# A change to a kernel

A Trainium2 kernel in raw Bass. Each change is traced through the code before it is run; then its result is given, and at the end why.

## The inputs

From the reference program:

~~~python
kernel_name = 'mk_gnn_preln_d4_gnn_r16_1c521f'
~~~

The reference program's inputs, by name, type and shape:

~~~text
x: float32 [3125, 256]
src: int32 [103125]
dst: int32 [103125]
edge_attr_18: float32 [103125, 18]
edge_attr_64: float32 [103125, 64]
edge_type_8: int32 [103125]
edge_weight: float32 [103125]
L0_gnn_Wqkv: float32 [256, 512]
L0_gnn_bqkv: float32 [512]
L0_gnn_Wk_rpe: float32 [18, 128]
L0_gnn_bk_rpe: float32 [128]
L0_gnn_Wq_rpe: float32 [18, 128]
L0_gnn_bq_rpe: float32 [128]
L1_gnn_Wq: float32 [256, 256]
L1_gnn_bq: float32 [256]
L1_gnn_Wk: float32 [256, 256]
L1_gnn_bk: float32 [256]
L1_gnn_Wv: float32 [256, 256]
L1_gnn_bv: float32 [256]
L1_gnn_We: float32 [64, 32]
L1_gnn_be: float32 [32]
L1_gnn_Wo: float32 [256, 256]
L1_gnn_bo: float32 [256]
L1_gnn_ln1_g: float32 [256]
L1_gnn_ln1_b: float32 [256]
L1_gnn_ln2_g: float32 [256]
L1_gnn_ln2_b: float32 [256]
L1_gnn_W1: float32 [256, 1024]
L1_gnn_b1: float32 [1024]
L1_gnn_W2: float32 [1024, 256]
L1_gnn_b2: float32 [256]
L1_gnn_alpha: float32 [1]
L1_gnn_beta: float32 [1]
L2_gnn_weight: float32 [8, 256, 256]
L2_gnn_gamma: float32 [256]
L2_gnn_beta: float32 [256]
L3_gnn_W: float32 [256, 256]
L3_gnn_attn_l: float32 [4, 64]
L3_gnn_attn_r: float32 [4, 64]
L3_gnn_bias: float32 [256]
~~~

## The kernel

This version passes the check below. Parts that the changes do not touch are left out, as marked.

~~~python
from contextlib import ExitStack, contextmanager
import concourse.bass as bass
from concourse import mybir
F32 = mybir.dt.float32
BF16 = mybir.dt.bfloat16
I32 = mybir.dt.int32
ALU = mybir.AluOpType
ACT = mybir.ActivationFunctionType
AX_X = mybir.AxisListType.X
P = 128
N, DIM, E = 3125, 256, 103125
BN = P - 2
NB = -(-N // BN)
# ... lines 14 to 22 left out
PAIRS = G // 2
# ... lines 24 to 39 left out
LN_EPS = 1e-5
class Order:
    def __init__(self, label, attrs, width, **words):
        self.label, self.attrs, self.width, self.words = label, attrs, width, words
class Layer:
    def __init__(self, kind, heads, order, q_width, koff):
        self.kind, self.heads, self.order = kind, heads, order
        self.q_width, self.koff = q_width, koff
        self.msg_width = DIM + heads
        self.out_width = DIM + 2 * heads
@contextmanager
def phase(nc, label):
    sems = []
    with ExitStack() as ctx:
        class Ph:
            @staticmethod
            def sbuf(name, shape, dt=F32):
                return ctx.enter_context(nc.sbuf_tensor(f"{label}_{name}", shape, dt))
            @staticmethod
            def sem(name):
                s = nc.alloc_semaphore(f"{label}_{name}")
                sems.append(s)
                return s
            @staticmethod
            def block():
                return nc.Block()
        yield Ph
        nc.clear_and_free_semaphores(sems)
        nc.all_engine_barrier()
def bc(ap, n):
    return ap.unsqueeze(len(ap.shape)).to_broadcast([*ap.shape, n])
def repeated(eng, count):
    yield 0
    with eng.Fori(1, count) as step:
        yield step
def build_constants(nc, C):
    with phase(nc, "const") as ph:
        pool_step = ph.sem("pool_step")
        with ph.block() as block:
            @block.gpsimd
            def _(pool):
                n = [0]
                def link(ins):
                    n[0] += 1
                    ins.then_inc(pool_step, 1)
                    pool.wait_ge(pool_step, n[0])
                for ident in (C.ident, C.ident_b):
                    link(pool.memset(ident[:], 0.0))
                    link(pool.affine_select(out=ident[:], in_=ident[:], compare_op=ALU.not_equal, fill=1.0,
                                            base=0, pattern=[[-1, P]], channel_multiplier=1))
                for tri, sign in ((C.lower, 1), (C.upper, -1)):
                    link(pool.memset(tri[:], 1.0))
                    link(pool.affine_select(out=tri[:], in_=tri[:], compare_op=ALU.is_gt, fill=0.0,
                                            base=0, pattern=[[-sign, P]], channel_multiplier=sign))
                link(pool.memset(C.to_next[:], 0.0))
                link(pool.affine_select(out=C.to_next[:], in_=C.to_next[:], compare_op=ALU.not_equal, fill=1.0,
                                        base=1, pattern=[[-1, P]], channel_multiplier=1))
                link(pool.affine_select(out=C.to_next[:], in_=C.to_next[:], compare_op=ALU.not_equal, fill=-1.0,
                                        base=0, pattern=[[-1, P]], channel_multiplier=1))
                link(pool.memset(C.ones[:], 1.0))
                link(pool.memset(C.zeros_b[:], 0.0))
                link(pool.iota(C.iota_i[:], pattern=[[1, P]], base=0, channel_multiplier=0))
                link(pool.tensor_copy(C.iota[:], C.iota_i[:]))
                link(pool.tensor_copy(C.iota_b[:], C.iota[:]))
                for odd in range(2):
                    link(pool.tensor_copy(C.columns[:, odd, :], C.iota[:]))
                for i in range(2):
                    link(pool.memset(C.columns[:, 1, BN + i:BN + i + 1], float(BN + 1 - i)))
                link(pool.iota(C.iota_i[:, 0:1], pattern=[[0, 1]], base=0, channel_multiplier=-1))
                link(pool.tensor_copy(C.minus_p[:], C.iota_i[:, 0:1]))
                link(pool.memset(C.far_blank[:, 0:DIM + MOST_HEADS], 0.0))
                link(pool.memset(C.far_blank[:, DIM + MOST_HEADS:DIM + 2 * MOST_HEADS], -BIG))
                for order in C.orders:
                    link(pool.memset(order.blank[:], 0.0))
                    for word, value in (("seg", BLANK_SEG), ("lo", BLANK_LO)):
                        link(pool.memset(order.blank[:, :, order.words[word]:order.words[word] + 1], value))
class EdgeKeys:
    def __init__(self, order, key, other):
        self.order, self.key, self.other = order, key, other
def sort_all(nc, C, A, x, by_src, by_dst, projected, kv0, q0):
    ps = C.psum
    ROUND = 4
    ROUNDS = ISTEPS // ROUND
    IOTA, SPARE, TABLE = 7, 1, 6
    PAIRS_OF_ROUNDS = ISTEPS // (2 * ROUND)
    LAST_ROUND = ISTEPS - PAIRS_OF_ROUNDS * 2 * ROUND
    H = projected.shape[1]
    FA = A["edge_attr_64"].shape[1]
    HALF = G // 2
    KV = kv0.shape[1]
    QW = q0.shape[2]
    QSCALE = 8 ** -0.5
    def at(j, b):
        return lambda k, o: j * (ROUND * k) + (b * k + o)
    def turn_of(j, b):
        return j * (ROUND // 2) + b // 2
    def opening(j, b, n):
        return isinstance(j, int) and j * ROUND + b < n
    def steps(eng, body):
        for j in repeated(eng, ROUNDS):
            for b in range(ROUND):
                body(j, b, (j, b + 1) if b + 1 < ROUND else (j + 1, 0), False)
        body(ROUNDS, 0, None, True)
    def fill_blank(eng, order):
        eng.dma_start(order.rec[0:EP].rearrange("(s p c) w -> p s (c w)", p=P, c=G),
                      order.blank[:].rearrange("p c w -> p (c w)").unsqueeze(1).to_broadcast([P, STEPS, G * order.width])
                      ).then_inc(order.blanked, 16)
    def rows_main(dram):
        return dram[0:MAIN * P, :].rearrange("(p j) a -> p j a", j=MAIN)
    def rows_rest(dram):
        return dram[MAIN * P:MAIN * P + RCOL * P, :].rearrange("(g p) a -> p g a", p=P)
    with phase(nc, "sort") as ph:
        src_i, dst_i, type_i = (ph.sbuf(name, [P, TI], I32) for name in ("src_i", "dst_i", "type_i"))
        weight = ph.sbuf("weight", [P, TI])
        rel_i = ph.sbuf("rel_i", [P, TI], I32)
        hi_i = ph.sbuf("hi_i", [P, TI], I32)
        lo_i = ph.sbuf("lo_i", [P, TI], I32)
        keys_of = (EdgeKeys(by_src, src_i, dst_i), EdgeKeys(by_dst, dst_i, src_i))
        for K in keys_of:
            name = K.order.label
            K.hi_b, K.lo_b = ph.sbuf(f"{name}_hi", [P, TI], BF16), ph.sbuf(f"{name}_lo", [P, TI], BF16)
            K.seg = ph.sbuf(f"{name}_seg", [P, TI])
            K.rec = ph.sbuf(f"{name}_rec", [P, ROUND, G, K.order.width])
            K.seg_prev, K.seg_head = ph.sbuf(f"{name}_prev", [P, TB]), ph.sbuf(f"{name}_head", [P, TB])
        hot_hi = ph.sbuf("hot_hi", [P, 2, HALF, P, 2], BF16)
        hot_lo = ph.sbuf("hot_lo", [P, 2, HALF, P, 2], BF16)
        hot_hi_t = ph.sbuf("hot_hi_t", [P, 2, G, P])
        hist = ph.sbuf("hist", [NB, P])
        cum = ph.sbuf("cum", [NB, P])
        full_i = ph.sbuf("full_i", [NB, 2], I32)
        room = ph.sbuf("room", [NB, 1])
        before_row = ph.sbuf("before_row", [NB, 1])
        end_row = ph.sbuf("end_row", [NB, 1])
        duo_i = ph.sbuf("duo_i", [NB, T // 2], I32)
        duo_f = ph.sbuf("duo_f", [NB, T // 2])
        behind = ph.sbuf("behind", [NB, T // 2])
        duo_at = ph.sbuf("duo_at", [1, T // 2])
        duo_hi = ph.sbuf("duo_hi", [1, STEPS])
        duo_lo = ph.sbuf("duo_lo", [1, STEPS])
        starts = ph.sbuf("starts", [NB, P])
        table = ph.sbuf("table", [P, 2, P])
        junk = ph.sbuf("junk", [P, G, 3 * P], BF16)
        earlier = ph.sbuf("earlier", [P, 2, P], BF16)
        base = ph.sbuf("base", [P, 2, G])
        rank = ph.sbuf("rank", [P, 2, G])
        pos_i = ph.sbuf("pos_i", [P, ROUND, G], I32)
        key_cur = ph.sbuf("key_cur", [P, 2, G])
        halves = ph.sbuf("halves", [P, 2, G, 2], BF16)
        ident_hi = ph.sbuf("ident_hi", [P, P], BF16)
        next_hi = ph.sbuf("next_hi", [P, 2, HALF, NB, 2], BF16)
        next_lo = ph.sbuf("next_lo", [P, 2, HALF, P, 2], BF16)
        round_hi = ph.sbuf("round_hi", [P, 2, ROUND, HALF, NB, 2], BF16)
        round_lo = ph.sbuf("round_lo", [P, 2, ROUND, HALF, P, 2], BF16)
        iota_twice = ph.sbuf("iota_twice", [P, P, 2], BF16)
        feat = ph.sbuf("feat", [P, ROUND, G, FA])
        feat_t = ph.sbuf("feat_t", [P, 2, HALF, P])
        feat_out = ph.sbuf("feat_out", [P, 2, G, H])
        duo_w = ph.sbuf("duo_w", [P, 2 * H])
        stats = ph.sbuf("stats", [P, 6])
        moments = ph.sbuf("moments", [P, 2])
        root = ph.sbuf("root", [P, 3])
        shift = ph.sbuf("shift", [P, 1])
        cur = ph.sbuf("cur", [P, DIM])
        cur_t = ph.sbuf("cur_t", [P, 2, P])
        qkv_w = ph.sbuf("qkv_w", [P, 2, QW + KV])
        qkv_b = ph.sbuf("qkv_b", [P, QW + KV])
        kv_row = ph.sbuf("kv_row", [P, KV])
# ... lines 207 to 282 left out
        def lay_out(dve, O, counts, done):
            dve.wait_ge(sums, 4 * done + 1)
            link(dve, dve.tensor_copy(hist[:], counts))
            link(dve, dve.tensor_tensor_scan(cum[:], C.ones[0:NB, :], hist[:], 0.0, ALU.mult, ALU.add))
            link(dve, dve.tensor_scalar(full_i[:, 0:1], cum[:, P - 1:P], float(DUO - 1), None, ALU.add))
            link(dve, dve.tensor_scalar(full_i[:, 1:2], full_i[:, 0:1], 8, None, ALU.arith_shift_right))
            dve.tensor_scalar(room[:], full_i[:, 1:2], float(DUO), None, ALU.mult).then_inc(starts_ready, 1)
            dve.wait_ge(starts_ready, 3 * done + 1)
            dve.wait_ge(sums, 4 * done + 2)
            link(dve, dve.tensor_copy(before_row[:], ps[0:NB, 1, 0:1]))
            dve.scalar_tensor_tensor(out=starts[:], in0=cum[:], scalar=before_row[:], in1=hist[:],
                                     op0=ALU.add, op1=ALU.subtract).then_inc(starts_ready, 1)
            link(dve, dve.tensor_tensor(end_row[:], before_row[:], room[:], ALU.add))
            dve.tensor_scalar(behind[:], duo_f[:], end_row[:], None, ALU.is_ge).then_inc(starts_ready, 1)
            dve.wait_ge(sums, 4 * done + 4)
            dve.tensor_scalar(O.has_edges[:], ps[:, 2, 0:NB], 0.0, None, ALU.is_gt)
            link(dve, dve.tensor_scalar(duo_at[:], ps[0:1, 3, 0:T // 2], float(NB - 1), None, ALU.min))
            duo = duo_at[:].rearrange("o (s m) -> o m s", m=PAIRS)
            link(dve, dve.scalar_tensor_tensor(out=duo_hi[:], in0=duo[:, 3], scalar=32.0, in1=duo[:, 2], op0=ALU.mult, op1=ALU.add))
            link(dve, dve.scalar_tensor_tensor(out=duo_lo[:], in0=duo[:, 1], scalar=32.0, in1=duo[:, 0], op0=ALU.mult, op1=ALU.add))
            dve.scalar_tensor_tensor(out=O.duo_block[:], in0=duo_hi[:], scalar=1024.0, in1=duo_lo[:], op0=ALU.mult, op1=ALU.add)
# ... lines 304 to 309 left out
        with ph.block() as block:
# ... lines 311 to 316 left out
            def _(dve):
# ... lines 318 to 338 left out
                lay_out(dve, by_src, ps[0:NB, 0, 0:P], 0)
# ... lines 340 to 348 left out
            def _(pe):
                pe.matmul(ps[0:NB, 0, 0:P], C.zeros_b[:, 0:NB], C.zeros_b[:], start=True, stop=False,
                          skip_group_check=True)
                def count(ready, r, steps_in):
                    pe.wait_ge(hist_ready, ready)
                    for b in range(steps_in):
                        for c in range(G):
                            last = pe.matmul(ps[0:NB, 0, 0:P], round_hi[:, r, b, c // 2, :, c % 2], round_lo[:, r, b, c // 2, :, c % 2],
                                             start=False, stop=False, skip_group_check=True)
# ... lines 358 to 363 left out
                pe.matmul(ps[0:NB, 0, 0:P], C.zeros_b[:, 0:NB], C.zeros_b[:], start=False, stop=True,
                          skip_group_check=True).then_inc(sums, 1)
                lay_out_sums(pe, 0)
        def scatter(K, attr_dram, words, beside):
# ... lines 368 to 387 left out
            with ph.block() as block:
                @block.sync
                def _(sp):
                    def body(j, b, ahead, tail):
# ... lines 392 to 402 left out
                        beside.sync(sp, j, b, tail)
                    steps(sp, body)
                    beside.sync_end(sp)
                @block.gpsimd
                def _(pool):
                    pool.wait_ge(O.blanked, 16)
                    def body(j, b, ahead, tail):
                        pool.wait_ge(words_ready, at(j, b)(1, 1))
                        pool.wait_ge(attrs_in[b // 2], j * 16 + (32 if tail else 16))
                        for d in range(PAIRS):
                            pool.wait_ge(pos_ready, at(j, b)(PAIRS, d + 1))
# ... lines 414 to 417 left out
                    steps(pool, body)
                    for b in range(ROUND):
                        pool.wait_ge(scattered[b], (ROUNDS + (b == 0)) * P)
                @block.scalar
                def _(act):
                    act.copy(table[0:NB, 0, :], starts[:]).then_inc(table_ready, 1)
                    beside.scalar_start(act)
                    def keys(j, b):
                        u, cols = b % 2, bass.ds(at(j, b)(G, 0), G)
                        act.copy(key_cur[:, u, :], K.key[:, cols])
                        act.copy(halves[:, u, :, 0], K.hi_b[:, cols])
                        act.copy(halves[:, u, :, 1], K.lo_b[:, cols]).then_inc(seg_ready, 1)
                    def turn(j, b, h):
                        act.wait_ge(turned, at(j, b)(2, h + 1))
                        act.copy(hot_hi_t[0:NB, b % 2, 4 * h:4 * h + 4, :], ps[0:NB, 0, :].rearrange("k (c e) -> k c e", c=4)
                                 ).then_inc(turned_copied, 1)
                    def record_words(j, b):
                        cols = bass.ds(at(j, b)(G, 0), G)
                        act.wait_ge(scattered[b], j * P)
                        act.sem_inc(words_begun, 1)
                        for w, src, whole in words:
                            last = act.copy((reci if whole else rec)[:, b, :, O.words[w]], src[:, cols])
                        last.then_inc(words_ready, 1)
                    keys(0, 0)
                    turn(0, 0, 0)
                    turn(0, 0, 1)
                    record_words(0, 0)
                    def body(j, b, ahead, tail):
                        n = at(j, b)
                        for d in range(PAIRS):
                            act.wait_ge(table_moved, n(PAIRS, d + 1))
                            act.wait_ge(looked_up, n(G, 2 * d))
                            act.copy(table[0:NB, (d + 1) % 2, :], ps[0:NB, TABLE, 0:P]).then_inc(table_ready, 1)
                            if ahead and d == 0:
                                if not opening(j, b, 1):
                                    act.wait_ge(pos_ready, n(PAIRS, 0))
                                keys(*ahead)
                            if ahead and d in (1, 2):
                                turn(*ahead, d - 1)
                            beside.scalar(act, j, b, d, tail)
                        if ahead:
                            record_words(*ahead)
                    steps(act, body)
                    beside.scalar_end(act)
                @block.vector
                def _(dve):
                    def one_hots(j, b):
                        position_ones(dve, K, hot_hi[:, b % 2, :, 0:NB, :], hot_lo[:, b % 2], bass.ds(at(j, b)(G, 0), G), hot_ready)
                    one_hots(0, 0)
                    def positions(j, b, d):
                        n, u, pair = at(j, b), b % 2, slice(2 * d, 2 * d + 2)
                        if d == 0:
                            dve.wait_ge(scattered[b], j * P)
                        dve.wait_ge(ranked, n(2, d // 2 + 1))
                        for i in range(2):
                            dve.wait_ge(row_used[i], n(4, d + 1))
                        dve.tensor_tensor(pos_i[:, b, pair], base[:, u, pair], rank[:, u, pair], ALU.add).then_inc(pos_ready, 1)
                    def body(j, b, ahead, tail):
                        n, u = at(j, b), b % 2
                        for h in range(2):
                            dve.wait_ge(keys_ready, n(2, h + 1))
                            for c in range(4 * h, 4 * h + 4):
                                first, mates = (0, P) if c % 2 else (1, 0)
                                end = P * (c % 4) + P
                                last = dve.scalar_tensor_tensor(out=junk[:, c, 0:P + mates].rearrange("p (t e) -> p t e", e=P),
                                                                in0=ps[:, 4 + h, end - P - mates:end].rearrange("p (t e) -> p t e", e=P),
                                                                scalar=key_cur[:, u, c:c + 1], in1=earlier[:, first:2, :],
                                                                op0=ALU.is_equal, op1=ALU.mult, accum_out=rank[:, u, c:c + 1])
                            last.then_inc(ranked, 1)
                            for c in range(4 * h, 4 * h + 4):
                                dve.wait_ge(looked_up, n(G, c + 1))
                                dve.scalar_tensor_tensor(out=junk[:, c, 2 * P:3 * P], in0=ps[:, 2 + c % 2, 0:P], scalar=1.0,
                                                         in1=hot_lo[:, u, c // 2, :, c % 2], op0=ALU.mult, op1=ALU.mult,
                                                         accum_out=base[:, u, c:c + 1]).then_inc(row_used[c % 2], 1)
                                if c % 4 >= 2:
                                    positions(j, b, c // 4 * 2 + c % 4 - 2)
                                if c == 1 and ahead:
                                    one_hots(*ahead)
                        beside.vector(dve, j, b, tail)
                    steps(dve, body)
                    beside.vector_end(dve)
                @block.tensor
                def _(pe):
                    pe.matmul(ps[:, TABLE, P:2 * P], C.zeros_b[:], C.zeros_b[:], start=True, stop=False, skip_group_check=True)
                    pe.matmul(ps[:, TABLE, 0:P], C.zeros_b[:], C.zeros_b[:], start=True, stop=False, skip_group_check=True)
                    pe.matmul(ps[0:NB, TABLE, 0:P], C.ident[0:NB, 0:NB], starts[:], start=False, stop=False, skip_group_check=True)
                    beside.tensor_start(pe)
                    def turn(j, b, h):
                        pe.wait_ge(hot_ready, at(j, b)(2, 2))
                        if not opening(j, b, 1) or h:
                            pe.wait_ge(turned_copied, at(j, b)(2, h))
                        for c in range(4):
                            last = pe.matmul(ps[:, 0, P * c:P * c + P], hot_hi[:, b % 2, 2 * h + c // 2, :, c % 2], C.ident_b[:],
                                             start=True, stop=True)
                        last.then_inc(turned, 1)
                    def keys(j, b, h, first=False):
                        pe.wait_ge(seg_ready, at(j, b)(1, 1))
                        if not first:
                            pe.wait_ge(ranked, at(j, b)(2, h) - 1)
                        for c in range(4):
                            for i, rows in enumerate((ident_hi, C.ident_b)):
                                last = pe.matmul(ps[:, 4 + h, P * c:P * c + P], halves[:, b % 2, 4 * h + c, i:i + 1].to_broadcast([P, P]),
                                                 rows[:], start=(i == 0), stop=(i == 1))
                        last.then_inc(keys_ready, 1)
                    turn(0, 0, 0)
                    turn(0, 0, 1)
                    keys(0, 0, 0, True)
                    keys(0, 0, 1, True)
                    def body(j, b, ahead, tail):
                        n, u = at(j, b), b % 2
# ... lines 528 to 535 stand in the diff
                            last.then_inc(table_moved, 1)
                            for c in (2 * d, 2 * d + 1):
                                pe.wait_ge(row_used[c % 2], n(4, c // 2))
                                pe.matmul(ps[:, 2 + c % 2, 0:P], hot_hi_t[:, u, c, :], table[:, d % 2, :],
                                          start=True, stop=True).then_inc(looked_up, 1)
                            if ahead and d in (1, 2):
                                turn(*ahead, d - 1)
# ... lines 543 to 548 stand in the diff
        next_ready = ph.sem("next_ready")
        next_used = ph.sem("next_used")
        class FirstPass:
            @staticmethod
            def sync(sp, j, b, tail):
                if not opening(j, b, ROUND):
                    sp.wait_ge(feat_turned, at(j, b)(1, 1) - ROUND)
                if not tail:
                    sp.dma_start(feat[:, b], rows_main(feat_dram)[:, bass.ds(at(j, b)(G, 0), G), :]).then_inc(feat_in[b], 16)
                else:
                    sp.dma_start(feat[:, b, 0:RCOL, :], rows_rest(feat_dram)).then_inc(feat_in[b], 16)
                    sp.dma_start(feat[0:RLAST, b, RCOL, :], feat_dram[E - RLAST:E, :]).then_inc(feat_last, 16)
            @staticmethod
            def sync_end(sp):
                pass
            @staticmethod
            def vector(dve, j, b, tail):
                u = b % 2
                if not opening(j, b, 2):
                    dve.wait_ge(next_used, at(j, b)(1, 0) - 1)
                position_ones(dve, keys_of[1], next_hi[:, u], next_lo[:, u], bass.ds(at(j, b)(G, 0), G), next_ready)
            @staticmethod
            def vector_end(dve):
                pass
            @staticmethod
            def tensor_start(pe):
                pe.wait_ge(duo_in, 32)
            @staticmethod
            def count(pe, u, tiles):
                for c in tiles:
                    last = pe.matmul(ps[0:NB, TABLE, P:2 * P], next_hi[:, u, c // 2, :, c % 2], next_lo[:, u, c // 2, :, c % 2],
                                     start=False, stop=False, skip_group_check=True)
                return last
            @classmethod
            def tensor_count(cls, pe, j, b):
                if opening(j, b, 1):
                    return
                pe.wait_ge(next_ready, at(j, b)(2, 0))
                cls.count(pe, (b + 1) % 2, range(G)).then_inc(next_used, 1)
            @staticmethod
            def multiply(pe, j, b):
                pe.wait_ge(feat_taken, at(j, b)(1, 1))
                for i in range(HALF):
                    last = pe.matmul(ps[:, SPARE, 2 * H * i:2 * H * i + 2 * H], feat_t[:, b % 2, i, :], duo_w[:], start=True, stop=True)
                last.then_inc(feat_made, 1)
            @classmethod
            def tensor(cls, pe, j, b, d, tail):
                if d == 0 and not opening(j, b, 1):
                    cls.multiply(pe, *((j, b - 1) if b else (j - 1, ROUND - 1)))
                if d == 2:
                    if tail:
                        pe.wait_ge(feat_last, 16)
                    pe.wait_ge(feat_in[b], j * 16 + 16)
                    if not opening(j, b, 1):
                        pe.wait_ge(feat_staged, at(j, b)(1, 0))
                    for i in range(HALF):
                        last = pe.transpose(ps[:, SPARE, P * i:P * i + P], feat[:, b, 2 * i:2 * i + 2, :].rearrange("p c a -> p (c a)"),
                                            C.ident[:])
                    last.then_inc(feat_turned, 1)
            @classmethod
            def tensor_end(cls, pe):
                cls.multiply(pe, ROUNDS, 0)
                pe.wait_ge(next_ready, 2 * ISTEPS)
                cls.count(pe, (ISTEPS + 1) % 2, range(G))
                pe.matmul(ps[0:NB, TABLE, P:2 * P], C.zeros_b[:, 0:NB], C.zeros_b[:], start=False, stop=True,
                          skip_group_check=True).then_inc(sums, 1)
            @staticmethod
            def scalar_start(act):
                fill_blank(act, by_dst)
            @staticmethod
            def stage(act, j, b):
                act.wait_ge(feat_made, at(j, b)(1, 1))
                act.wait_ge(feat_stored[b % 2], turn_of(j, b) * 16)
                act.copy(feat_out[:, b % 2], ps[:, SPARE, 0:HALF * 2 * H].rearrange("p (c w) -> p c w", c=G)).then_inc(feat_staged, 1)
            @classmethod
            def scalar(cls, act, j, b, d, tail):
                last = None if opening(j, b, 1) else ((j, b - 1) if b else (j - 1, ROUND - 1))
                if d == 1 and last:
                    cls.stage(act, *last)
                if d == 2 and last:
                    act.wait_ge(feat_staged, at(*last)(1, 1))
                    act.dma_start(rows_main(projected)[:, bass.ds(at(*last)(G, 0), G), :], feat_out[:, last[1] % 2]
                                  ).then_inc(feat_stored[last[1] % 2], 16)
                if d == 3:
                    act.wait_ge(feat_turned, at(j, b)(1, 1))
                    act.copy(feat_t[:, b % 2], ps[:, SPARE, :].rearrange("p (i e) -> p i e", i=HALF)).then_inc(feat_taken, 1)
            @classmethod
            def scalar_end(cls, act):
                cls.stage(act, ROUNDS, 0)
                act.wait_ge(feat_staged, ISTEPS)
                act.dma_start(rows_rest(projected), feat_out[:, 0, 0:RCOL, :]).then_inc(feat_stored[0], 16)
                act.dma_start(projected[E - RLAST:E, :], feat_out[0:RLAST, 0, RCOL, :]).then_inc(feat_stored[0], 16)
                act.wait_ge(feat_stored[0], (ISTEPS // 2 + 2) * 16)
                act.wait_ge(feat_stored[1], ISTEPS // 2 * 16)
                for heads, far in C.far_tables:
                    lead = MOST_HEADS - heads
                    act.dma_start(far[0:FAR_ROWS].rearrange("(p c) w -> p c w", p=P),
                                  C.far_blank[:, lead:lead + DIM + 2 * heads].unsqueeze(1).to_broadcast([P, FAR_ROWS // P, DIM + 2 * heads])
                                  ).then_inc(C.far_blanked, 16)
        scatter(keys_of[0], A["edge_attr_18"], [("seg", keys_of[0].seg, False), ("lo", keys_of[0].lo_b, False), ("idx", dst_i, True)], FirstPass)
        with ph.block() as block:
            @block.vector
            def _(dve):
                lay_out(dve, by_dst, ps[0:NB, TABLE, P:2 * P], 1)
                dve.wait_ge(weights_in, 32)
                dve.wait_ge(x_in, 32)
                dve.tensor_scalar(qkv_b[:, 0:QW], qkv_b[:, 0:QW], QSCALE, None, ALU.mult)
            @block.tensor
            def _(pe):
                lay_out_sums(pe, 1)
        moments_ready = ph.sem("moments_ready")
        moments_begun = ph.sem("moments_begun")
        root_done = ph.sem("root_done")
        shift_ready = ph.sem("shift_ready")
        cur_ready = ph.sem("cur_ready")
        cur_turned = ph.sem("cur_turned")
        cur_copied = ph.sem("cur_copied")
        qkv_done = ph.sem("qkv_done")
        qkv_staged = ph.sem("qkv_staged")
        kv_stored = ph.sem("kv_stored")
        stores_begun = ph.sem("stores_begun")
        class SecondPass:
            @staticmethod
            def store(sp, j):
                sp.wait_ge(qkv_staged, j * 2 + 2)
                sp.sem_inc(stores_begun, 1)
                sp.dma_start(kv0[bass.ds(j * BN, BN), :], kv_row[0:BN, :]).then_inc(kv_stored, 16)
            @classmethod
            def sync(cls, sp, j, b, tail):
                if b == 1 and not opening(j, b, ROUND):
                    cls.store(sp, j - 1)
            @classmethod
            def sync_end(cls, sp):
                cls.store(sp, ROUNDS - 1)
                sp.wait_ge(kv_stored, ROUNDS * 16)
            @staticmethod
            def vector(dve, j, b, tail):
                if tail:
                    return
                if b == 0:
                    block_x = x[:, bass.ds(j, 1), :].rearrange("p o w -> p (o w)")
                    dve.bn_stats(out=stats[:], in_=block_x).then_inc(moments_ready, 1)
                    dve.wait_ge(moments_ready, j * 3 + 1)
                    dve.sem_inc(moments_begun, 1)
                    dve.bn_aggr(out=moments[:], in_=stats[:]).then_inc(moments_ready, 1)
                    dve.wait_ge(moments_ready, j * 3 + 2)
                    dve.tensor_scalar(root[:, 0:1], moments[:, 1:2], LN_EPS, None, ALU.add).then_inc(moments_ready, 1)
                if b == 1:
                    dve.wait_ge(root_done, j + 1)
                    dve.reciprocal(root[:, 2:3], root[:, 1:2]).then_inc(shift_ready, 1)
                    dve.wait_ge(shift_ready, j * 2 + 1)
                    dve.scalar_tensor_tensor(out=shift[:], in0=moments[:, 0:1], scalar=-1.0, in1=root[:, 2:3],
                                             op0=ALU.mult, op1=ALU.mult).then_inc(shift_ready, 1)
                if b == 3:
                    dve.wait_ge(qkv_done, j + 1)
                    dve.wait_ge(kv_stored, j * 16)
                    dve.scalar_tensor_tensor(out=q0[:, bass.ds(j, 1), :].rearrange("p o w -> p (o w)"), in0=ps[:, SPARE, 0:QW], scalar=QSCALE,
                                             in1=qkv_b[:, 0:QW], op0=ALU.mult, op1=ALU.add).then_inc(qkv_staged, 1)
                    dve.tensor_tensor(kv_row[:], ps[:, SPARE, QW:QW + KV], qkv_b[:, QW:QW + KV], ALU.add).then_inc(qkv_staged, 1)
            @staticmethod
            def vector_end(dve):
                pass
            @staticmethod
            def tensor_start(pe):
                pass
            @staticmethod
            def tensor_count(pe, j, b):
                pass
            @staticmethod
            def tensor(pe, j, b, d, tail):
                if tail or b != 2:
                    return
                if d == 0:
                    pe.wait_ge(cur_ready, j + 1)
                    pe.wait_ge(qkv_staged, j * 2)
                    for k in range(2):
                        last = pe.transpose(ps[:, SPARE, P * k:P * k + P], cur[:, P * k:P * k + P], C.ident[:])
                    last.then_inc(cur_turned, 1)
                if d == 2:
                    pe.wait_ge(cur_copied, j + 1)
                    for k in range(2):
                        last = pe.matmul(ps[:, SPARE, 0:QW + KV], cur_t[:, k, :], qkv_w[:, k, :], start=(k == 0), stop=(k == 1))
                    last.then_inc(qkv_done, 1)
            @staticmethod
            def tensor_end(pe):
                pass
            @staticmethod
# ... lines 736 to 738 left out
            def scalar(act, j, b, d, tail):
# ... lines 740 to 748 left out
                if b == 2 and d == 1:
                    act.wait_ge(cur_turned, j + 1)
                    act.copy(cur_t[:], ps[:, SPARE, 0:2 * P].rearrange("p (k e) -> p k e", k=2)).then_inc(cur_copied, 1)
# ... lines 752 to 759 left out
        with ph.block() as block:
            @block.sync
            def _(sp):
                with nc.allow_non_contiguous_dma(reason="one word per tile"):
                    for i, K in enumerate(keys_of):
                        O = K.order
# ... lines 766 to 793 left out
def make_constants(nc, ctx):
    def sb(name, shape, dt=F32):
        return ctx.enter_context(nc.sbuf_tensor(name, shape, dt))
    C = Consts()
    C.psum = ctx.enter_context(nc.psum_tensor("banks", [P, 8, 512], F32))
    C.ident, C.ident_b = sb("ident", [P, P]), sb("ident_b", [P, P], BF16)
    C.lower, C.upper = sb("lower", [P, P]), sb("upper", [P, P])
    C.ones, C.to_next = sb("ones", [P, P]), sb("to_next", [P, P])
    C.zeros_b = sb("zeros_b", [P, P], BF16)
    C.iota, C.iota_i, C.iota_b = sb("iota", [P, P]), sb("iota_i", [P, P], I32), sb("iota_b", [P, P], BF16)
    C.columns, C.minus_p = sb("columns", [P, 2, P]), sb("minus_p", [P, 1])
    C.far_blank = sb("far_blank", [P, DIM + 2 * MOST_HEADS])
    C.far_blanked = nc.alloc_semaphore("far_blanked")
    return C
def make_order(nc, ctx, label, attrs, width, **words):
    def sb(name, shape, dt=F32):
        return ctx.enter_context(nc.sbuf_tensor(f"{label}_{name}", shape, dt))
    O = Order(label, attrs, width, **words)
    O.rec = nc.dram_tensor(f"{label}_records", (EP, width), F32, kind="Internal").ap()
# ... lines 813 to 816 left out
    O.blanked = nc.alloc_semaphore(f"{label}_blanked")
    return O
def blocks_of(eng, O, j, b, bufs):
    word = eng.value_load(O.duo_block[0:1, bass.ds(j * bufs + b, 1)])
    return [((word >> (5 * m)) & 31).with_bounds(min_val=0, max_val=NB - 1) for m in range(PAIRS)]
def edge_layer(nc, C, L, label, tab, q, acc, weights):
    kind, H, O, koff = L.kind, L.heads, L.order, L.koff
    MW, OW, ps = L.msg_width, L.out_width, C.psum
# ... lines 825 to 830 left out
    DU = PAIRS if kind < 3 else 1
# ... lines 832 to 870 left out
    with phase(nc, label) as ph:
# ... lines 872 to 890 left out
        pair_sums = ph.sbuf("pair_sums", [P, HELD, PAIRS, OW])
# ... lines 892 to 934 left out
        with ph.block() as block:
# ... lines 936 to 957 left out
            def _(pool):
                if kind == 0:
                    pool.memset(w_attr[:], 0.0).then_inc(cleared, 1)
                def body(j, b):
                    r = b % BUFS
                    pool.wait_ge(rec_in[b // LOAD], j * 16 + 16)
                    for c in range(G):
                        if c % 4 == 0:
                            if not first_steps(j, b, BUFS):
                                pool.wait_ge(summed, at(j, b)(PAIRS, c // 2 + 2) - BUFS * PAIRS)
# ... lines 968 to 973 left out
            def _(pe):
# ... lines 975 to 1007 left out
                def expand(j, b, pairs):
# ... lines 1009 to 1018 left out
                    for m in pairs:
                        bank = BANKS[(PAIRS * b + m) % 3]
                        out = ps[:, bank, :].rearrange("p (c w) -> p c w", c=2)
                        rows = q[:, bass.ds(blocks[m], 1), :].rearrange("p o w -> p (o w)")
                        if not (isinstance(j, int) and j == 0 and PAIRS * b + m < 3):
                            pe.wait_ge(edges_used, n(PAIRS, m) - 2)
                        pe.wait_ge(hot_t_ready, n(2, m // 2 + 1))
                        if kind == 0:
                            pe.wait_ge(front_copied, n(1, 1))
                            u = 2 * (m % 2)
                            pe.matmul(ps[:, bank, :], attr_t[:, b % 2, m // 2, :], w_attr[:, u:u + 2, :].rearrange("k c w -> k (c w)"),
                                      start=True, stop=False, skip_group_check=True)
                        for c in range(2):
                            last = pe.matmul(out[:, c, 2 * P - QW:2 * P], hot_t[:, b % 2, 2 * m + c, :], rows, start=(kind == 1),
                                             stop=(kind == 1 or c == 1), skip_group_check=True)
# ... lines 1034 to 1056 left out
                def sums(j, b, h):
# ... lines 1058 to 1061 left out
                    for m in (2 * h, 2 * h + 1):
                        if not (first_steps(j, b, 1) and m < 2):
                            pe.wait_ge(sums_copied, n(PAIRS, m) - 1)
# ... lines 1065 to 1069 left out
                def with_past(j, b, m):
                    n = at(j, b)
                    block = blocks_of(pe, O, j, b, UNROLL)[m]
                    if not (first_steps(j, b, 1) and m == 0):
                        pe.wait_ge(acc_kept, n(PAIRS, m))
# ... lines 1075 to 1136 left out
            def _(act):
# ... lines 1138 to 1164 left out
                def one_hot(j, b, between=None):
# ... lines 1166 to 1172 left out
                    if not first_steps(j, b, 2):
                        act.wait_ge(summed, n(PAIRS, 0) - PAIRS)
# ... lines 1175 to 1183 left out
                def move_sums(j, b, pairs):
# ... lines 1185 to 1188 left out
                    for m in pairs:
                        act.wait_ge(summed, n(PAIRS, m + 1))
# ... lines 1191 to 1195 left out
                        if not first_steps(j, b, 1):
                            act.wait_ge(added, n(PAIRS, m) - (PAIRS - 1))
                        act.copy(pair_sums[:, b % HELD, m, :], ps[:, 6 + m % 2, 0:OW]).then_inc(sums_copied, 1)
                    if PAIRS - 1 in pairs and (b % HELD == HELD - 1 or b == size(j) - 1):
                        held = b % HELD + 1
                        act.wait_ge(sums_copied, n(PAIRS, PAIRS))
                        act.dma_start(ends_rows[:, bass.ds(at(j, b + 1 - held)(PAIRS, 0), held * PAIRS), :],
# ... lines 1203 to 1246 left out
            def _(dve):
# ... lines 1248 to 1271 left out
                def scan(j, b, beside):
# ... lines 1273 to 1278 left out
                    if beside:
                        tie(*beside)
# ... lines 1281 to 1283 left out
                    if beside:
                        place(*beside)
# ... lines 1286 to 1290 left out
                def add_sums(j, b, blocks, m):
                    n = at(j, b)
                    dve.wait_ge(sums_copied, n(PAIRS, m + 1))
                    if not (first_steps(j, b, 1) and m == 0):
                        dve.wait_ge(added, n(PAIRS, m))
# ... lines 1296 to 1306 left out
                def bank_of(b, m):
                    return ps[:, BANKS[(PAIRS * b + m) % 3], :].rearrange("p (c w) -> p c w", c=2)
                def key_half(j, b, h):
# ... lines 1310 to 1315 left out
                    if kind == 0:
                        for m in (2 * h, 2 * h + 1):
                            k2 = kv[:, r, 2 * m:2 * m + 2, 0:QW]
                            dve.wait_ge(at_edges, n(PAIRS, m + 1))
# ... lines 1320 to 1325 left out
                def multiply_half(j, b, h):
                    n, r = at(j, b), b % BUFS
                    for m in (2 * h, 2 * h + 1):
                        k2 = kv[:, r, 2 * m:2 * m + 2, 0:QW]
                        dve.wait_ge(keyed, n(keyed_links, m + 1 if kind == 0 else h + 1))
                        dve.wait_ge(at_edges, n(PAIRS, m + 1))
                        by = bank_of(b, m)[:, :, QW:2 * QW] if kind == 0 else bank_of(b, m)
                        dve.tensor_tensor(k2, by, k2, ALU.mult).then_inc(edges_used, 1)
                def finish_scores(j, b, between):
# ... lines 1335 to 1345 left out
                    dve.wait_ge(edges_used, n(PAIRS, PAIRS))
# ... lines 1347 to 1401 left out
def relation_sums(nc, C, O, label, tab, acc):
# ... lines 1403 to 1405 left out
    ps = C.psum
# ... lines 1407 to 1410 left out
    IOTA = 7
# ... lines 1412 to 1427 left out
    with phase(nc, label) as ph:
# ... lines 1429 to 1439 left out
        with ph.block() as block:
# ... lines 1441 to 1466 left out
            def _(pe):
                def body(j, b, ahead):
                    n = at(j, b)
                    if not opening(j, b, SETS):
                        pe.wait_ge(added, n(PAIRS, 0) - (SETS - 1) * PAIRS)
                    pe.wait_ge(hot_ready, n(1, 1))
                    for m in range(PAIRS):
# ... lines 1474 to 1481 left out
            def _(dve):
                dve.tensor_copy(ps[:, IOTA, 0:P], C.iota[:]).then_inc(cleared, 1)
                dve.wait_ge(cleared, 1)
                def one_hot(j, b):
# ... lines 1486 to 1488 left out
                    dve.tensor_tensor(hot[:, b % SETS], ps[:, IOTA, 0:P].unsqueeze(1).to_broadcast([P, G, P]), bc(rec[:, b, :, lo], P),
# ... lines 1490 to 1494 left out
                def body(j, b, ahead):
# ... lines 1496 to 1505 left out
                    for m in range(PAIRS):
                        if not (opening(j, b, 1) and m == 0):
                            dve.wait_ge(added, n(PAIRS, m))
# ... lines 1509 to 1577 left out
        pool.indirect_dma_start(S.far_dram, bass.IndirectOffsetOnAxis(ap=S.row_i[:, k:k + 1], axis=0), S.sums[:, k, :], None
                                ).then_inc(S.far_out, 16)
# ... lines 1580 to 1627 left out
def group_join(dve, L, S, home, g, done, extra=0):
# ... lines 1629 to 1654 left out
def split_parts(nc, C, L, ph, S, beside=Alone):
    H, O, MW, OW, ps = L.heads, L.order, L.msg_width, L.out_width, C.psum
    dh = DIM // H
    with ph.block() as block:
        @block.gpsimd
        def _(pool):
# ... lines 1661 to 1665 left out
            beside.gpsimd(pool)
        @block.sync
        def _(sp):
# ... lines 1669 to 1672 left out
            beside.sync(sp)
            load_parts(sp, S)
        @block.tensor
        def _(pe):
# ... lines 1677 to 1685 left out
            beside.tensor(pe)
        @block.scalar
        def _(act):
# ... lines 1689 to 1693 left out
            beside.scalar(act)
        @block.vector
        def _(dve):
# ... lines 1697 to 1731 left out
            beside.vector(dve)
# ... lines 1733 to 1747 left out
        last = dve.bn_aggr(out=M.moments[:, b, :], in_=M.stats[:, b, :])
# ... lines 1749 to 1761 left out
    ps, O = C.psum, L.order
# ... lines 1763 to 1766 left out
        S = Parts(ph, L, far_dram)
# ... lines 1768 to 1968 left out
    ps, O = C.psum, L.order
# ... lines 1970 to 1979 left out
        S = Parts(ph, L, far_dram)
# ... lines 1981 to 2296 left out
    ps = C.psum
# ... lines 2298 to 2502 left out
def combine(nc, C, L, label, far_dram, home, target, bias_dram, out):
    O = L.order
    with phase(nc, label) as ph:
        S = Parts(ph, L, far_dram)
# ... lines 2507 to 2545 left out
def build(nc, A, out):
    with ExitStack() as ctx:
        C = make_constants(nc, ctx)
        by_src = make_order(nc, ctx, "by_src", 18, 24, one=18, seg=19, lo=20, idx=21)
        by_dst = make_order(nc, ctx, "by_dst", 32, 40, seg=32, lo=33, idx=34, rel=35, weight=36)
        C.orders = (by_src, by_dst)
# ... lines 2552 to 2555 left out
        C.ends = table("ends", TB * P, DIM + 2 * MOST_HEADS)
        C.far_tables = [(heads, table(f"far{i}", FAR_ROWS + TB * P, DIM + 2 * heads))
                        for i, heads in enumerate((16, 8, A["L3_gnn_attn_l"].shape[0]))]
# ... lines 2559 to 2562 left out
        with nc.sbuf_tensor("acc0", [P, NB, L.out_width], F32) as acc:
            with nc.sbuf_tensor("q0", [P, NB, P], F32) as q:
                sort_all(nc, C, A, x, by_src, by_dst, table("edge_projected", E, 32), kv0, q)
# ... lines 2566 to 2572 left out
        L = Layer(1, H1, by_dst, DIM, DIM)
# ... lines 2574 to 2582 left out
        L = Layer(3, H3, by_dst, H3, H3)
        with nc.sbuf_tensor("right3", [P, NB, H3], F32) as right:
            with nc.sbuf_tensor("agg2", [P, NB, DIM], F32) as agg:
                relation_sums(nc, C, by_dst, "edges2", rel, agg)
# ... lines 2587 to 2612 left out
~~~

## The check

Each version is built for the chip and then run in the instruction-level simulator with its race detector on. The run must end, and the outputs must be finite and agree with the reference within bounds. A version can fail by a data race, a semaphore race, a deadlock, NaN or inf, wrong values, a read of memory that it has not written, or a refusal by the build. The simulator fills memory that was never written with NaN and refuses most reads of bytes that still belong to an earlier tile.

## Change 1, to the kernel above

~~~diff
--- before.py
+++ after.py
@@ -528,8 +528,6 @@
                         pe.wait_ge(turned_copied, n(2, 2))
                         for d in range(PAIRS):
                             pe.wait_ge(table_ready, n(PAIRS, d + 1))
-                            if d == 0:
-                                beside.tensor_count(pe, j, b)
                             for c in (2 * d, 2 * d + 1):
                                 last = pe.matmul(ps[:, TABLE, 0:P], hot_hi[:, u, c // 2, :, c % 2], hot_lo[:, u, c // 2, :, c % 2],
                                                  start=False, stop=False, skip_group_check=True)
@@ -543,6 +541,8 @@
                             if ahead and d in (2, 3):
                                 keys(*ahead, d - 2)
                             beside.tensor(pe, j, b, d, tail)
+                            if d == PAIRS - 1:
+                                beside.tensor_count(pe, j, b)
                     steps(pe, body)
                     pe.wait_ge(table_ready, PAIRS * ISTEPS + 1)
                     beside.tensor_end(pe)
~~~

### Trace

1. The diff has two hunks, both in the PE body of `scatter`.
   - Hunk 1 removes `if d == 0: beside.tensor_count(pe, j, b)`, which stood just after `pe.wait_ge(table_ready, n(PAIRS, d + 1))`.
   - Hunk 2 adds `if d == PAIRS - 1: beside.tensor_count(pe, j, b)` after `beside.tensor(...)`.
   - It touches PSUM bank `TABLE` = 6, columns `P:2 * P`, rows `0:NB`; it reads `next_hi`/`next_lo`; it uses semaphores `next_ready` and `next_used`. `SecondPass.tensor_count` is `pass`, so only the first scatter changes.

2. Constants: `hot_hi_t[..., 4 * h:4 * h + 4, :]` for two halves gives G = 8, so `PAIRS = G // 2` = 4. The call moves from d = 0 to the end of d = 3. Write s for the step number, so `at(j, b)(k, o)` is k*s + o.

3. Does the move starve `next_used`? At step s ≥ 2 the DVE waits for `next_used` ≥ s - 1, then writes buffer s % 2.
   - PE reaches s - 1 at the end of its step s - 1, when it counts buffer (s - 2) % 2, the one about to be overwritten.
   - At s = 2 the DVE needs 1, given at the end of PE step 1. At s = 50 it needs 49, given at the end of step 49. The semaphore value protects the buffer.

4. Could that be a cycle? The count of PE step s waits for `next_ready` ≥ 2*s, which the DVE reaches at the end of its step s - 1; that needs `next_used` ≥ s - 2 from PE step s - 2. Every dependence goes backwards in steps. The other PE waits on the DVE in step s - 1 (`row_used`, `ranked`, `hot_ready` of the step ahead) are met inside steps s - 1 or s, before the `beside.vector` call of s. No deadlock.

5. The tail: `body(ROUNDS, 0, None, True)` counts step ISTEPS - 2, with buffer (0 + 1) % 2 = 1. `tensor_end` then counts buffer (ISTEPS + 1) % 2 after `next_ready` ≥ 2*ISTEPS. The tail has b = 0, so ISTEPS is odd and that is buffer 0. Each step is counted once, and the sums keep `start=False` on columns opened at the beginning. Values are unaffected.

6. Who else touches bank 6? ACT does `act.copy(table[0:NB, (d + 1) % 2, :], ps[0:NB, TABLE, 0:P]).then_inc(table_ready, 1)` after `table_moved` ≥ 4*s + d + 1 and `looked_up` ≥ 8*s + 2*d. It reads columns 0:P, the count writes P:2P, but bank and quadrants are the same. The Trainium skill's PSUM page states that a TensorE write and a ScalarE read of one bank and quadrant at once collide even at disjoint columns.

7. Before the change, at step s and d = 0, PE had waited for `table_ready` ≥ 4*s + 1. The start copy gives 1 and each body copy gives 1, so 4*s + 1 means all copies through step s - 1, d = 3 are complete. ACT's next copy needs `table_moved` ≥ 4*s + 1, attached to a later PE matmul. The count lay in a window where ACT could not be reading.

8. After the change, at step s = 1, d = 3: PE waits for `table_ready` ≥ 8, covering ACT's copies through d = 2. It issues the table matmuls and increments `table_moved` to 8. That releases ACT's d = 3 copy once `looked_up` ≥ 14, which the d = 2 lookups give. PE goes on to the count with no wait for `table_ready` ≥ 9.

9. Does some other wait between order that copy before the count?
   - Lookups c = 6, 7 wait for `row_used[c % 2]` ≥ 4*s + 3, from DVE reads of banks 2 and 3 for c = 4, 5.
   - `keys(*ahead, 1)` waits for `seg_ready` of step s + 1, incremented by ACT at d = 0, and for `ranked` from DVE.
   - `FirstPass.tensor` acts only at d = 0 and d = 2.
   - The count waits for `next_ready` ≥ 2*s, from DVE step s - 1.
   None follows ACT's d = 3 copy. The first wait that does is `table_ready` of d = 0 in step s + 1, after the count.

10. Could the copy be ordered after the count instead? `table_moved` fires before the count and nothing the copy waits on comes later, so no. This repeats at step 50 and at the tail, where the closing `table_ready` wait comes after the count too. Step 0 escapes because `opening(j, b, 1)` returns.

11. Weighing: the buffers, counts, tail and sums hold. The bank-6 read by ACT at d = 3 and the moved PE writes have no order in either direction from step 1 on. The lookups may often leave the copy time to finish, but no semaphore says so. The forecast is a PSUM bank conflict reported as a race.

Verdict before the run: it fails with a data race (chance of passing: 12 in 100).

### Result

The version failed with a data race.

~~~text
PsumBankConflict: PSUM bank conflict (core 0): Activation READ(banks) and the earlier PE WRITE(banks) both use PSUM bank 6, partitions 0-31, and nothing orders them: the earlier instruction is PE instruction #939 and engine Activation is only synchronized with PE instructions through #922.
Prior Instruction I-2356 :  PE Matmult out=[dt.float32@banks_set+3200:[[4096, 25], [1, 128]]] in=[dt.bfloat16@sort_next_lo_set+768:[[2048, 128], [2, 128]], dt.bfloat16@sort_next_hi_set+150:[[400, 128], [2, 25]]] start_tensor_calc=False stop_tensor_calc=False tile_size=(128, 32) tile_position=(0, 0) 
Current Instruction I-1126 : ACT TensorCopy wait:S[sort_by_src_looked_up]>=14 out=[dt.float32@sort_table_set:[[256, 25], [1, 128]]] in=[dt.float32@banks_set+3072:[[4096, 25], [1, 128]]]  update:S[sort_by_src_table_ready]++1
~~~

## Trying a fix

Steps 8 and 9 found this: the Activation read waiting for `looked_up` >= 14 is step 1's `d = 3` copy; PE #939 is the moved count, in bank 6. A repair needs a wait for `table_ready` >= 9 at step 1 before the count: `n(PAIRS, PAIRS + 1)`.

~~~diff
--- before.py
+++ after.py
@@ -543,4 +543,5 @@
                             beside.tensor(pe, j, b, d, tail)
                             if d == PAIRS - 1:
+                                pe.wait_ge(table_ready, n(PAIRS, PAIRS + 1))
                                 beside.tensor_count(pe, j, b)
                     steps(pe, body)
~~~

The count now follows ACT's `d = 3` copy, and ACT's next copy needs a `table_moved` that PE gives later. From PE, ACT's copy needs only matmuls already issued, so no cycle appears; the tail's threshold equals the closing `PAIRS * ISTEPS + 1`. `SecondPass` takes the wait too, with the threshold that its next step or its closing wait asks for. A left-out ACT wait in that pass, or a second hidden race, is the small remaining risk. Chance of passing: 93 in 100.

The patched version passed the check.

The run confirms the added wait in the simulator; the patched version was not run on a chip. It cures the fault: ACT's last copy of a step precedes the count. The try says that a repair needs that wait; that wait is needed only while the call stays at the end of the step, the count in bank 6, partitions 0-31, and nothing else orders the count and ACT's `d = 3` copy. Printed code shows another place, which does without it: directly after the `table_ready` wait at `d == PAIRS - 1`, before the table matmuls release the copy; this was not tried.

## Why change 1 failed

The rule is in the message and the Trainium skill's PSUM page: two engines on one bank and quadrant at once collide, even at disjoint columns. Before the change, the count sat between the `table_ready` wait at d = 0 and the table matmuls that release ACT's next copy. On a chip such an overlap raises an error and mostly gives the reader wrong data (not run).

The trace in hindsight. Steps 6 to 10 reached the real cause, and step 8 decided it: it named the step, the copy and both of its waits before the run. Step 9's search found no wait before the count that follows the copy, and the message agrees.

Recounted, these hold: `table_ready` 8 at that point is 1 + 4 + 3 copies, the `row_used` threshold is 4*s + 3, and the count's buffer at step 1 is 0.

The pass of the patched version, which keeps the call at the end of the step, also supports in the simulator what steps 3 to 5 say of `next_used`, deadlock and the tail. That ISTEPS is odd was inferred, since its definition is left out. No second fault showed.

To carry over. When an engine's access to PSUM is moved, list which other engines read or write any column of that bank and quadrant, and check that at the new place waits still order each such pair, directly or through other waits; disjoint columns do not keep them apart.
